# A change to a kernel

A Trainium2 kernel in raw Bass. Each change is traced through the code before it is run; then its result is given, and at the end why.

## The inputs

From the reference program:

~~~python
kernel_name = 'mk_adj_preln_d1_adj_512_03c6d8'
_drawn_inputs = setup_inputs
def setup_inputs(seed: int = 0):
    np.random.seed(seed)
    _w = jnp.asarray
    def _rec_inputs():
        import jax
        import jax.numpy as jnp
        _gk = jax.random.key(seed)
        x = 7.34e-05 + 1 * jax.random.normal(jax.random.fold_in(_gk, 1), (16, 1024, 512), jnp.float32)
        _w = (1.0 + jnp.arange(1024, dtype=jnp.float32)) ** -0.5
        _w = _w / _w.mean()
        _pij = jnp.clip(0.015625 * _w[:, None] * _w[None, :], 0.0, 1.0)
        _a = jax.random.uniform(jax.random.fold_in(_gk, 2), (1024, 1024)) < _pij
        _a = jnp.logical_or(_a, jnp.swapaxes(_a, -1, -2))
        _a = jnp.logical_or(_a, jnp.eye(1024, dtype=bool))
        _af = _a.astype(jnp.float32)
        adj = _af
        return x, adj
    x, adj = _rec_inputs()
    def _L0_gnn_setup():
        import jax, jax.numpy as jnp
        import numpy as np
        B, N, D, H = (16, 1025, 512, 8)
        LN_EPS = 1e-05
        def _make_mask(key, n):
            n_proto = n - 1
            adj = jax.random.bernoulli(key, 0.03, (n_proto, n_proto)).astype(jnp.float32)
            adj = jnp.clip(adj + adj.T + jnp.eye(n_proto, dtype=jnp.float32), 0.0, 1.0)
            mask = jnp.zeros((n, n), dtype=jnp.float32)
            mask = mask.at[0, :].set(1.0).at[:, 0].set(1.0)
            mask = mask.at[1:, 1:].set(adj)
            return mask
        key = jax.random.key(seed)
        ks = jax.random.split(key, 7)
        s = 1.0 / np.sqrt(D)
        return {'x': jax.random.normal(ks[0], (B, N, D), dtype=jnp.float32), 'w_qkv': jax.random.uniform(ks[1], (D, 3 * D), dtype=jnp.float32, minval=-s, maxval=s), 'w_proj': jax.random.uniform(ks[2], (D, D), dtype=jnp.float32, minval=-s, maxval=s), 'b_proj': jnp.zeros((D,), dtype=jnp.float32), 'ln_gamma': jnp.ones((D,), dtype=jnp.float32), 'ln_beta': jnp.zeros((D,), dtype=jnp.float32), 'attn_mask': _make_mask(ks[3], N)}
    _L0_gnn_all = _L0_gnn_setup()
    _L0_gnn_in = {k: v for k, v in _L0_gnn_all.items() if k in ('w_qkv', 'w_proj', 'b_proj', 'ln_gamma', 'ln_beta', )}
    del _L0_gnn_all
    return {
        "x": x,
        "adj": adj,
        "L0_gnn_w_qkv": _L0_gnn_in["w_qkv"],
        "L0_gnn_w_proj": _L0_gnn_in["w_proj"],
        "L0_gnn_b_proj": _L0_gnn_in["b_proj"],
        "L0_gnn_ln_gamma": _L0_gnn_in["ln_gamma"],
        "L0_gnn_ln_beta": _L0_gnn_in["ln_beta"],
    }
def setup_inputs(seed=0):
    import zlib
    import numpy as np
    out = dict(_drawn_inputs(seed))
    spreads = {'L0_gnn_b_proj': (0.0, 0.1), 'L0_gnn_ln_gamma': (1.0, 0.2), 'L0_gnn_ln_beta': (0.0, 0.1)}
    factors = {}
    for name, (base, spread) in spreads.items():
        noise = np.random.default_rng([zlib.crc32(name.encode()), seed]).standard_normal(out[name].shape)
        drawn = base * np.exp(spread * noise) if base else spread * noise
        out[name] = jnp.asarray(drawn.astype(out[name].dtype))
    for name, factor in factors.items():
        out[name] = (out[name] * factor).astype(out[name].dtype)
    return out
~~~

## The kernel

This version passes the check below. Parts that the changes do not touch are left out, as marked.

~~~python
# ... lines 1 to 3 stand in the diff
from concourse import mybir
P = 128
B, N, D = 16, 1024, 512
HEADS = 8
HD = D // HEADS
TILES = N // P
KT = D // P
PAIRS = HEADS // 2
CHUNKS = TILES // 2
SLOTS = PAIRS * TILES
# ... lines 14 to 17 left out
F16 = mybir.dt.float16
# ... lines 19 to 28 left out
H_SCALE_LOG2 = 8
W_TOP_LOG2 = 13
ATT_LOG2 = -8
OUT_OF_PSUM = 2.0 ** (ATT_LOG2 - H_SCALE_LOG2)
P_SCALE = 2.0 ** 14
# ... lines 34 to 40 stand in the diff
    (("qk", 3, 1), 0), (("qk", 3, 2), 0), (("qk", 3, 3), 0), (("v", 0, 0), 1),
    (("v", 0, 1), 1), (("qk", 0, 0), 1), (("qk", 0, 1), 1), (("v", 0, 2), 1),
    (("qk", 0, 2), 1), (("v", 0, 3), 1), (("proj", 0), 0), (("proj", 1), 0),
# ... lines 44 to 57 stand in the diff
    unit, of = SLOT[s]
# ... lines 59 to 71 stand in the diff
    with ExitStack() as ctx:
        def sb(name, shape, dt):
            return ctx.enter_context(nc.sbuf_tensor(name, shape, dt))
        def psum(name, shape, dt):
            return ctx.enter_context(nc.psum_tensor(name, shape, dt))
        def sem(name):
            return ctx.enter_context(nc.semaphore(name))
# ... lines 79 to 86 left out
        ident = sb("ident", [P, P], F32)
        ht = sb("ht", [P, 2, KT, N], F16)
        ht_hi, ht_lo = ht[:, 0], ht[:, 1]
        q_hi = sb("q_hi", [P, 2, N], F16)
        q_lo = sb("q_lo", [P, 2, N], F16)
        k_hi = sb("k_hi", [P, 2, N], F16)
        k_lo = sb("k_lo", [P, 2, N], F16)
# ... lines 94 to 108 stand in the diff
        inv_b = sb("inv_b", [P, 2, 2 * P], F32)
        o_f = sb("o_f", [P, 2, 2 * P], F32)
# ... lines 111 to 120 left out
        x_next = w_stage[:].rearrange("p k n -> p (k n)")[:, 0:TILES * D].rearrange("p (t n) -> p t n", t=TILES)
        h_rows = [h_first[:], *(x_next[:, t, :].bitcast(F16) for t in range(TILES - 1))]
        probs = (probs_even[:], w_stage[:].rearrange("p k n -> p (k n)")[:, TILES * D:].rearrange("p (h n) -> p h n", h=2))
# ... lines 124 to 130 left out
        clamped_bits = sb("clamped_bits", [P, 2], I32)
        w_scale = sb("w_scale", [P, 2], I32)
# ... lines 133 to 139 stand in the diff
        ps_o = psum("ps_o", [P, 2 * P], F32)
        ps_f = psum("ps_f", [P, HALF], F32)
        spare = [ps_f[:], *(ps_t[:, half].rearrange("p a n -> p (a n)") for half in range(2))]
        late = {2: ps_f[:], 3: ps_s[:, 0, 0:HALF], 4: ps_s[:, 0, HALF:N], 5: ps_s[:, 1, 0:HALF], 6: ps_s[:, 1, HALF:N],
# ... lines 144 to 150 left out
        x_next_loaded = [sem(f"x_next_loaded{half}") for half in range(2)]
# ... lines 152 to 157 left out
        consts_ready = sem("consts_ready")
        w_spread_out = sem("w_spread_out")
        w_prep = sem("w_prep")
        w_top_ready = sem("w_top_ready")
        w_max_ready = sem("w_max_ready")
        scale_ready = sem("scale_ready")
        w_high = sem("w_high")
        w_ready = sem("w_ready")
# ... lines 166 to 172 stand in the diff
        inv_out = sem("inv_out")
        inv_back = [sem(f"inv_back{c}") for c in range(2)]
        transposed = sem("transposed")
        pt_high = sem("pt_high")
        pt_ready = sem("pt_ready")
        heads_ready = sem("heads_ready")
# ... lines 179 to 193 left out
        h_turned = [sem(f"h_turned{t}") for t in range(TILES)]
# ... lines 195 to 206 left out
        def count(unit, b):
            if unit[0] in ("proj", "ht"):
                return b * TILES + unit[1] + 1
            if unit[0] == "qk":
                return (b * PAIRS + unit[1]) * 4 + unit[2] + 1
            return (b * 2 + unit[1]) * 4 + unit[2] + 1
        def since(eng, signal, n):
            if isinstance(n, int) and n <= 0:
                return
            eng.wait_ge(signal, n)
# ... lines 217 to 226 left out
        def run(batch):
            for b in range(B):
# ... lines 229 to 238 stand in the diff
                    sp.wait_ge(out_stored[r], 16 * stores(b, t - RING))
                elif b == 0:
                    sp.wait_ge(done["ht"], t + 1)
                else:
                    sp.wait_ge(out_stored[r], 16 * stores(b - 1, t + RING))
                sp.dma_start(xt[:, r, :], x_tiles[b * TILES + t]).then_inc(x_loaded[r], 16)
            def store(b, t):
                r = t % RING
                sp.wait_ge(out_ready, b * TILES + t + 1)
                sp.dma_start(out_tiles[b * TILES + t], xt[:, r, :]).then_inc(out_stored[r], 16)
            def turn_rows(b, t):
                sp.wait_ge(done["v"], count(("v", 1, 3), b - 1))
                sp.wait_ge(done["qk"], count(("qk", PAIRS - 1, 1 if t < TILES // 2 else 3), b - 1))
                sp.wait_ge(h_split, (b - 1) * TILES + t + 1)
# ... lines 253 to 258 stand in the diff
                sp.dma_start(inv_rows[n % 2].rearrange("r (block q) -> block r q", q=BLOCK),
                             inv_turned[:, n % 2, :]).then_inc(inv_out, 16)
            def spread_sums(n):
                sp.wait_ge(inv_out, 16 * (n + 1))
                rows = inv_rows[n % 2].rearrange("(h s) q -> h (s q)", s=2)
                since(sp, o_scaled, n - 1)
                for h in range(2):
                    sp.dma_start(inv_b[h * HD:(h + 1) * HD, n % 2, :],
                                 rows[h:h + 1, :].broadcast_to([HD, 2 * P])).then_inc(inv_back[n % 2], 16)
            def batch(b, first, last):
# ... lines 269 to 294 stand in the diff
            for k in range(KT):
                sp.dma_start(w_stage[:, k, :], w_rows[k]).then_inc(w_loaded[k], 16)
            sp.dma_start(x_first, x[0].rearrange("(t p) d -> p t d", p=P)[:, RING:TILES, :]).then_inc(x_first_loaded, 16)
            adj_rows = adj.rearrange("(t p) n -> p t n", p=P)
            for half in range(2):
                if half == 1:
                    sp.dma_start(wo_stage, w_proj.rearrange("(k p) n -> p k n", p=P)).then_inc(w_out_loaded, 16)
                tiles = slice(half * TILES // 2, (half + 1) * TILES // 2)
                sp.dma_start(adj_stage[:, tiles, :], adj_rows[:, tiles, :]).then_inc(adj_loaded[half], 16)
            for row, tile, signal in ((b_proj, bias_b, bias_loaded), (gamma, gamma_b, gamma_loaded),
# ... lines 305 to 311 stand in the diff
                sp.dma_start(out_tiles[(B - 1) * TILES + t], x_next[:, t, :]).then_inc(out_stored[t % RING], 16)
            for r in range(RING):
                sp.wait_ge(out_stored[r], 16 * stores(B - 1, RING + r))
        @block.tensor
        def _(pe):
            def scores(b, s):
                w, j = s // TILES, s % TILES
                a, rows = w % 2, slice(j * P, (j + 1) * P)
                if j == 0:
                    pe.wait_ge(read["qk"], (b * PAIRS + w) * 4 + 3)
                if j == TILES // 2:
                    pe.wait_ge(read["qk"], (b * PAIRS + w) * 4 + 4)
                since(pe, exp_ready, 2 * (b * SLOTS + s))
                for n in range(2):
                    keys = slice(n * HALF, (n + 1) * HALF)
                    for i, (q, k) in enumerate(((q_lo, k_hi), (q_hi, k_lo), (q_hi, k_hi))):
                        for h in range(2):
                            part = slice(h * HD, (h + 1) * HD)
# ... lines 330 to 349 stand in the diff
                    for ve, pe_ in ((1, 0), (0, 1), (0, 0)):
# ... lines 351 to 357 stand in the diff
            def values_of(b, s, first):
                part = (s + 1) % 2
# ... lines 360 to 364 left out
            def split_matmuls(dst, stationary, moving, tiles):
                for k in tiles:
                    for sa, mo in ((0, 1), (1, 0), (0, 0)):
                        last = nc.tensor.matmul(dst, stationary(k, sa), moving(k, mo), start=(k == 0 and mo == 1),
# ... lines 369 to 371 left out
            def do(unit, part, parts, b, before, bank):
# ... lines 373 to 375 left out
                if kind in ("qk", "v") and part == 0:
                    first_tile, tiles = (4 * (unit[2] // 2), 4) if kind == "qk" else (2 * unit[2], 2)
# ... lines 378 to 389 left out
                elif kind == "qk":
# ... lines 391 to 393 left out
                    last = split_matmuls(bank, lambda k, e: w_[e][:, k, col:col + P],
                                         lambda k, e: h_[e][:, k, rows], tiles)
                else:
                    _, half, i = unit
                    col = 2 * D + half * 2 * P
                    for e2 in range(2 * part // parts, 2 * (part + 1) // parts):
                        rows = slice((2 * i + e2) * P, (2 * i + e2 + 1) * P)
                        last = split_matmuls(bank[:, e2 * 2 * P:(e2 + 1) * 2 * P],
# ... lines 402 to 405 left out
            def h_transposes(b, t, tile, bank):
                pe.wait_ge(h_ready, b * TILES + t + 1)
                for k in range(KT):
                    last = nc.tensor.transpose(bank[:, k * P:(k + 1) * P], tile[:, k * P:(k + 1) * P], ident[:])
                last.then_inc(done["ht"], 1)
            def batch(b, first, last):
                before = (("ht", 6), 0) if first else (SLOT[SLOTS - 1][0], b - 1)
                for s in range(SLOTS):
                    g = b * SLOTS + s
                    behind = s > 0 or not first
                    here = unit_at(s, first, last)
                    if first and s == SLOTS - 2:
# ... lines 418 to 428 stand in the diff
                    if here:
                        before = (here[0], b + here[1])
            def spread_top(matrix):
                pe.wait_ge(w_top_ready, matrix + 1)
                nc.tensor.transpose(ps_o[:, 0:P], w_spread[:], ident[:]).then_inc(w_spread_out, 1)
# ... lines 434 to 440 left out
            for k in range(KT):
                pe.wait_ge(w_ready, k + 1)
                for i in range(2):
                    do(("qk", 0, i), k, KT, 0, None, spare_qk[i])
# ... lines 445 to 453 stand in the diff
            for part in range(2):
                values(B - 1, PAIRS - 1, CHUNKS - 1, part)
            for t in range(4, TILES):
                do(("proj", t), 0, 1, B - 1, (("proj", 2), B - 1) if t == 7 else None, late[t])
        @block.vector
        def _(dve):
            def invert_sums(n):
                dve.wait_ge(exp_ready, 4 * n + 4)
                nc.vector.reciprocal(inv_sum[:, n % 2, 0:4].rearrange("p (h s) -> p s h", h=2),
                                     row_sum[:, 2 * n % RING:2 * n % RING + 2, :]).then_inc(inverted, 1)
            def turn_sums(n):
# ... lines 465 to 478 stand in the diff
                dve.wait_ge(scores_ready, g + 1)
                carry_wait()
                nc.vector.tensor_tensor_reduce(ps_s[:, h, :], ps_s[:, h, :], mask[:, j, :], score_scale[:],
                                               HUGE, ALU.add, ALU.min, neg_max[:, h:h + 1]).then_inc(masked, 1)
            def scale_heads(n):
# ... lines 484 to 490 stand in the diff
                dve.wait_ge(high["ht"], b * TILES + t + 1)
                rows = slice(t * P, (t + 1) * P)
                nc.vector.scalar_tensor_tensor(
                    out=ht_lo[:, :, rows], in0=bank.rearrange("p (k n) -> p k n", k=KT),
                    scalar=2.0 ** H_SCALE_LOG2, in1=ht_hi[:, :, rows], op0=ALU.mult,
                    op1=ALU.subtract).then_inc(read["ht"], 1)
            def take(unit, b, bank):
# ... lines 498 to 505 left out
                elif kind == "qk":
                    _, pair, i = unit
                    to, of = (q_lo, q_hi) if i % 2 else (k_lo, k_hi)
# ... lines 509 to 520 left out
            def o_statistics(t, n):
                dve.wait_ge(read["proj"], n)
                nc.vector.bn_stats(o_st[:, t % 2, :], o_t[:, t % 2, :]).then_inc(o_stats, 1)
                dve.wait_ge(o_stats, n)
                carry_wait()
                nc.vector.bn_aggr(o_mv[:, t % 2, :], o_st[:, t % 2, :]).then_inc(o_moments, 1)
            def standardise(b, t):
                n = b * TILES + t + 1
                dve.wait_ge(o_dev, n)
                since(dve, out_ready, n - 2)
                nc.vector.tensor_scalar(norm_t[:, t % 2, :], o_t[:, t % 2, :], o_mv[:, t % 2, 0:1], o_aff[:, t % 2, 1:2],
                                        ALU.subtract, ALU.mult).then_inc(o_normed, 1)
# ... lines 533 to 536 left out
            def finish_late(t):
                n = (B - 1) * TILES + t + 1
                dve.wait_ge(o_moments, n)
                since(dve, out_ready, n - 2)
                nc.vector.scalar_tensor_tensor(
                    out=norm_t[:, t % 2, :], in0=o_t[:, t % 2, :], scalar=o_mv[:, t % 2, 0:1], in1=gamma_b[:],
                    op0=ALU.subtract, op1=ALU.mult).then_inc(o_normed, 1)
                dve.wait_ge(o_normed, n)
                dve.wait_ge(o_dev, n)
                dve.wait_ge(x_plus_o, n + 2)
                nc.vector.scalar_tensor_tensor(
                    out=x_next[:, t, :], in0=norm_t[:, t % 2, :], scalar=o_aff[:, t % 2, 1:2],
                    in1=x_next[:, t, :], op0=ALU.mult, op1=ALU.add).then_inc(out_ready, 1)
            def x_statistics(b, t):
                n = b * TILES + t + 1
                first = isinstance(b, int) and b == 0
                if first and t < RING:
                    dve.wait_ge(x_loaded[t], 16)
# ... lines 555 to 561 stand in the diff
                carry_wait()
                nc.vector.bn_aggr(x_mv[:, t % 2, :], x_st[:, t % 2, :]).then_inc(x_moments, 1)
# ... lines 564 to 594 stand in the diff
                        scale(1)
                    if first and s == 7:
# ... lines 597 to 610 left out
            def scale(matrix):
# ... lines 612 to 652 left out
            prep(nc.vector.tensor_scalar(
                product_bits[:, 0:1], clamped_bits[:, 0:1], 2.0,
                -float((127 + 2 * (W_TOP_LOG2 + ATT_LOG2) + ATT_LOG2_SCALE) << MANT), ALU.mult, ALU.add))
            prep(nc.vector.tensor_scalar(score_scale[:], product_bits[:, 0:1].bitcast(F32), -1.0, None, ALU.mult))
            for i in range(3):
# ... lines 658 to 671 stand in the diff
            finish_late(3)
            scale_heads(g // 2)
# ... lines 674 to 677 left out
        def _(act):
            def high_ht(b, t, bank):
                act.wait_ge(done["ht"], b * TILES + t + 1)
                rows = slice(t * P, (t + 1) * P)
                nc.scalar.activation(ht_hi[:, :, rows], bank.rearrange("p (k n) -> p k n", k=KT),
                                     ACT.Copy, scale=2.0 ** H_SCALE_LOG2).then_inc(high["ht"], 1)
            def high_v(unit, b, bank):
                _, half, i = unit
                act.wait_ge(done["v"], count(unit, b))
                nc.scalar.activation(v[:, half, 0, 2 * i:2 * i + 2, :], bank.rearrange("p (e n) -> p e n", e=2),
                                     ACT.Copy, scale=OUT_OF_PSUM).then_inc(high["v"], 1)
            def high_qk(unit, b, bank):
                _, pair, i = unit
                to = q_hi if i % 2 else k_hi
# ... lines 692 to 707 stand in the diff
                nc.scalar.activation(ot_hi[:, w, c * 2 * P:(c + 1) * 2 * P], o_f[:, n % 2, :],
                                     ACT.Copy).then_inc(ot_high, 1)
# ... lines 710 to 718 stand in the diff
                act.wait_ge(h_ready, n + TILES)
                if t:
                    act.wait_ge(h_split, n - 1)
                elif b > 1:
                    act.wait_ge(h_turned[0], 16 * (b - 1))
                nc.scalar.activation(h_rows[t][:, 0:D], x_next[:, t, :], ACT.Copy).then_inc(h_high, 1)
            def relu_norm(b, t):
                act.wait_ge(x_affine, b * TILES + t + 1)
                tile = ln_tile(t, isinstance(b, int) and b == 0)
                nc.scalar.activation(tile, tile, ACT.Relu,
                                     bias=x_aff[:, t % 2, 3:4], scale=x_aff[:, t % 2, 1:2]).then_inc(h_ready, 1)
# ... lines 730 to 750 stand in the diff
                        relu_norm(b + 1, STATS_AT[s - 1])
                    if first and s == 6:
                        act.wait_ge(scale_ready, 2)
                        nc.scalar.activation(wo_hi[:], wo_stage, ACT.Copy,
                                             scale=w_scale[:, 1:2].bitcast(F32)).then_inc(w_high, 1)
# ... lines 756 to 764 left out
            for k in range(KT):
                nc.scalar.activation(w_hi[:, k, :], w_stage[:, k, :], ACT.Copy,
                                     scale=w_scale[:, 0:1].bitcast(F32)).then_inc(w_high, 1)
                if k + 1 < KT:
                    high_ht(0, KT + k + 1, spare[(KT + k + 1) % len(spare)])
                if KT + k + 2 < TILES:
# ... lines 771 to 780 stand in the diff
        def _(pool):
            def x_scale_and_shift(b, t):
                n, a = b * TILES + t + 1, t % 2
                pool.wait_ge(x_moments, n)
                since(pool, h_ready, n - 2)
                nc.gpsimd.tensor_tensor(x_aff[:, a, 0:1], x_mv[:, a, 1:2], eps[:], ALU.add).then_inc(x_var, 1)
                nc.gpsimd.tensor_tensor(x_aff[:, a, 2:3], x_mv[:, a, 0:1], minus_one[:], ALU.mult).then_inc(x_neg, 1)
                pool.wait_ge(x_var, n)
                nc.gpsimd.tensor_tensor(x_aff[:, a, 1:2], x_aff[:, a, 0:1], minus_half[:], ALU.pow).then_inc(x_dev, 1)
                pool.wait_ge(x_neg, n)
                pool.wait_ge(x_dev, n)
                if b:
                    nc.gpsimd.tensor_tensor(x_aff[:, a, 1:2], x_aff[:, a, 1:2], h_scale[:], ALU.mult).then_inc(x_grown, 1)
                    pool.wait_ge(x_grown, n - TILES)
                nc.gpsimd.tensor_tensor(x_aff[:, a, 3:4], x_aff[:, a, 2:3], x_aff[:, a, 1:2],
                                        ALU.mult).then_inc(x_affine, 1)
# ... lines 797 to 800 left out
            def reciprocal_deviation(b, t):
                n, a = b * TILES + t + 1, t % 2
                pool.wait_ge(o_moments, n)
                nc.gpsimd.tensor_tensor(o_aff[:, a, 0:1], o_mv[:, a, 1:2], eps[:], ALU.add).then_inc(o_var, 1)
                pool.wait_ge(o_var, n)
                nc.gpsimd.tensor_tensor(o_aff[:, a, 1:2], o_aff[:, a, 0:1], minus_half[:], ALU.pow).then_inc(o_dev, 1)
# ... lines 807 to 810 left out
            def low_heads(n):
# ... lines 812 to 814 left out
                nc.gpsimd.tensor_tensor(ot_lo[:, w, rows], o_f[:, n % 2, :], ot_hi[:, w, rows],
                                        ALU.subtract).then_inc(ot_ready, 1)
            def low_rows(b, t):
                n = (b - 1) * TILES + t + 1
# ... lines 819 to 827 stand in the diff
                reciprocal_deviation(B - 1, t)
            def finish(b, t):
                n, r = b * TILES + t + 1, t % RING
                pool.wait_ge(o_normed, n)
                nc.gpsimd.tensor_tensor(norm_t[:, t % 2, :], norm_t[:, t % 2, :], gamma_b[:], ALU.mult).then_inc(o_gamma, 1)
                pool.wait_ge(o_gamma, n)
                pool.wait_ge(x_plus_o, n + 2)
                nc.gpsimd.tensor_tensor(xt[:, r, :], xt[:, r, :], norm_t[:, t % 2, :], ALU.add).then_inc(out_ready, 1)
# ... lines 836 to 863 stand in the diff
            nc.gpsimd.memset(inv_sum[:], 0.0).then_inc(sums_cleared, 1)
# ... lines 865 to 871 stand in the diff
                pool.wait_ge(adj_loaded[j // (TILES // 2)], 16)
                nc.gpsimd.tensor_scalar(mask[:, j, :], adj_stage[:, j, :], 0.0, MASKED, ALU.is_equal,
                                        ALU.mult).then_inc(mask_ready, 1)
# ... lines 875 to 880 stand in the diff
            begin_late(3)
            low_heads(B * SLOTS // 2 - 1)
# ... lines 883 to 898 left out
~~~

## The check

Each version is built for the chip and then run in the instruction-level simulator with its race detector on. The run must end, and the outputs must be finite and agree with the reference within bounds. A version can fail by a data race, a semaphore race, a deadlock, NaN or inf, wrong values, a read of memory that it has not written, or a refusal by the build. The simulator fills memory that was never written with NaN and refuses most reads of bytes that still belong to an earlier tile.

## Change 1, to the kernel above

~~~diff
--- before.py
+++ after.py
@@ -1,3 +1,4 @@
+import math
 from contextlib import ExitStack
 import numpy as np
 import concourse.bass as bass
@@ -34,7 +35,7 @@
 MANT = 23
 SLOT = (
     (("proj", 2), -1), (("qk", 0, 3), 0), (("proj", 3), -1), (("qk", 1, 0), 0),
-    (("proj", 4), -1), (("qk", 1, 1), 0), (("proj", 5), -1), (("qk", 1, 2), 0),
+    (("proj", 4), -1), (("qk", 1, 1), 0), (("qk", 1, 2), 0), (("proj", 5), -1),
     (("proj", 6), -1), (("qk", 1, 3), 0), (("proj", 7), -1), (("qk", 2, 0), 0),
     (("qk", 2, 1), 0), (("qk", 2, 2), 0), (("qk", 2, 3), 0), (("v", 1, 0), 0),
     (("v", 1, 1), 0), (("v", 1, 2), 0), (("v", 1, 3), 0), (("qk", 3, 0), 0),
@@ -44,14 +45,16 @@
 )
 assert len(SLOT) == SLOTS
 FIRST = (
-    (("v", 0, 0), 0), (("v", 0, 1), 0), (("v", 0, 2), 0), (("qk", 0, 3), 0), (("v", 0, 3), 0),
+    (("v", 0, 0), 0), (("v", 0, 1), 0), (("qk", 0, 3), 0), (("v", 0, 2), 0), (("v", 0, 3), 0),
     (("qk", 1, 0), 0), (("qk", 1, 1), 0), (("qk", 1, 2), 0), None, (("qk", 1, 3), 0), None,
 )
-SPLIT_AT = {14 + t: t for t in range(TILES)}
+STATS_AT = {6: 0, 12: 1, 13: 2, 14: 3, 15: 4, 16: 5, 17: 6, 18: 7}
+SPLIT_AT = {10: 0, 17: 1, 18: 2, 19: 3, 20: 4, 21: 5, 22: 6, 23: 7}
 TURN_AT = {21: (0, 1), 22: (2, 3), 23: (4,), 24: (5,), 25: (6,), 26: (7,)}
-STATS_AT = {12 + t: t for t in range(TILES)}
-LOAD_AT = {22: (0, 0), 23: (1, 0), 24: (2, 0), 25: (3, 0), 2: (4, -1), 4: (5, -1), 5: (6, -1), 7: (7, -1)}
-STORE_AT = {1: 0, 2: 1, 3: 2, 5: 3, 7: 4, 9: 5, 11: 6, 13: 7}
+BETA_AT = {12 + t: t for t in range(TILES)}
+NEXT_AT = {1 + t: t for t in range(TILES)}
+LOAD_AT = {22: (0, 0), 24: (1, 0), 26: (2, 0), 28: (3, 0), 4: (4, -1), 5: (5, -1), 7: (6, -1), 9: (7, -1)}
+STORE_AT = {3: 0, 4: 1, 5: 2, 7: 3, 9: 4, 12: 5, 13: 6, 15: 7}
 def unit_at(s, first, last):
     if first and s < len(FIRST):
         return FIRST[s]
@@ -59,13 +62,16 @@
     if last and of > 0:
         return None
     return unit, of
-def unit_before(s, first, last):
-    if s:
-        return unit_at(s - 1, first, last)
+def unit_ago(s, slots, first, last):
+    if s >= slots:
+        return unit_at(s - slots, first, last)
     if first:
         return None
-    unit, of = SLOT[SLOTS - 1]
+    unit, of = SLOT[SLOTS + s - slots]
     return unit, of - 1
+def proj_ago(s, slots, first, last):
+    unit = unit_ago(s, slots, first, last)
+    return (unit[0][1], unit[1]) if unit and unit[0][0] == "proj" else None
 def build(nc, x, adj, w_qkv, w_proj, b_proj, gamma, beta, out):
     x_tiles = x.rearrange("b (t p) d -> (b t) p d", p=P)
     out_tiles = out.rearrange("b (t p) d -> (b t) p d", p=P)
@@ -94,15 +100,18 @@
         v = sb("v", [P, 2, 2, TILES, 2 * P], F16)
         probs_even = sb("probs_even", [P, 2, N], F32)
         pt = sb("pt", [P, 2, 2, 2, TILES, 2 * P], F16)
+        p_half = sb("p_half", [P, 2, 2, N], F16)
         ot_hi = sb("ot_hi", [P, PAIRS, N], F16)
         ot_lo = sb("ot_lo", [P, PAIRS, N], F16)
         xt = sb("xt", [P, RING, D], F32)
         o_t = sb("o_t", [P, 2, D], F32)
         h_first = sb("h_first", [P, 2 * D], F16)
         h_scale = sb("h_scale", [P, 1], F32)
-        extra = sb("extra", [P, 7168], F16)
         norm_t = sb("norm_t", [P, 2, D], F32)
         neg_max = sb("neg_max", [P, 2], F32)
+        grown_max = sb("grown_max", [P, 2], F32)
+        log_scale = sb("log_scale", [P, 1], F32)
+        heads_scale = sb("heads_scale", [P, 1], F32)
         row_sum = sb("row_sum", [P, RING, 2], F32)
         inv_sum = sb("inv_sum", [P, 2, BLOCK], F32)
         inv_turned = sb("inv_turned", [P, 2, BLOCK], F32)
@@ -133,7 +142,7 @@
         product_bits = sb("product_bits", [P, 2], I32)
         score_scale = sb("score_scale", [P, 1], F32)
         proj_scale = sb("proj_scale", [P, 1], I32)
-        adj_stage = pt[:].rearrange("p a e h t n -> p (a e h t n)").bitcast(F32).rearrange("p (t n) -> p t n", t=TILES)
+        adj_stage = pt[:].rearrange("p c h e t n -> p (c h e t n)").bitcast(F32).rearrange("p (t n) -> p t n", t=TILES)
         inv_rows = nc.dram_tensor("inv_rows", (2, BLOCK, P), F32).ap()
         ps_s = psum("ps_s", [P, 2, N], F32)
         ps_t = psum("ps_t", [P, 2, 4, P], F32)
@@ -166,7 +175,11 @@
         mask_ready = sem("mask_ready")
         scores_ready = sem("scores_ready")
         masked = sem("masked")
+        max_grown = sem("max_grown")
         exp_ready = sem("exp_ready")
+        p_high = sem("p_high")
+        p_split = sem("p_split")
+        p_turned = [[sem(f"p_turned{e}{a}") for a in range(2)] for e in range(2)]
         sums_cleared = sem("sums_cleared")
         inverted = sem("inverted")
         inv_in_rows = sem("inv_in_rows")
@@ -229,10 +242,9 @@
                 batch(b, b == 0, b == B - 1)
         @block.sync
         def _(sp):
-            def load_x_next(b, half):
-                tiles = slice(half * TILES // 2, (half + 1) * TILES // 2)
-                x_rows = x[b].rearrange("(t p) d -> p t d", p=P)
-                sp.dma_start(x_next[:, tiles, :], x_rows[:, tiles, :]).then_inc(x_next_loaded[half], 16)
+            def load_x_next(b, t):
+                x_rows = x[b].rearrange("(t p) d -> t p d", p=P)
+                sp.dma_start(x_next[:, t, :], x_rows[t]).then_inc(x_next_loaded[t // (TILES // 2)], 16)
             def load_res(b, t):
                 r = t % RING
                 if t >= RING:
@@ -253,6 +265,14 @@
                 rows = slice(t * P, (t + 1) * P)
                 sp.dma_start(ht[:].rearrange("p e k n -> p (e k) n")[:, :, rows], h_rows[t],
                              transpose=True).then_inc(h_turned[t], 16)
+            def turn_probs(g, e):
+                n, a = g // 2, g % 2
+                sp.wait_ge(p_split if e else p_high, g + 1)
+                if n < 2:
+                    sp.wait_ge(mask_ready, TILES // 2 * (n + 1))
+                since(sp, heads_ready, n - 1)
+                sp.dma_start(pt[:, n % 2, 0, e, :, a * P:(a + 1) * P], p_half[:, a, e, :],
+                             transpose=True).then_inc(p_turned[e][a], 16)
             def send_sums(n):
                 sp.wait_ge(inv_in_rows, n + 1)
                 since(sp, inv_back[n % 2], 32 * (n // 2))
@@ -269,26 +289,30 @@
                 if first:
                     sp.wait_ge(w_ready, KT)
                 for s in range(SLOTS):
+                    g = b * SLOTS + s
+                    n = g // 2 - 1
+                    if g:
+                        turn_probs(g - 1, 0)
+                    if n >= 0 and s % 2 == 0:
+                        send_sums(n)
+                    if n >= 0 and s % 2 == 1:
+                        spread_sums(n)
+                    if g:
+                        turn_probs(g - 1, 1)
+                    if s in TURN_AT and not last:
+                        for t in TURN_AT[s]:
+                            turn_rows(b + 1, t)
+                    if s == 1 and not first:
+                        for t in range(TILES):
+                            sp.wait_ge(h_turned[t], 16 * b)
+                    if s in NEXT_AT:
+                        load_x_next(b if last else b + 1, NEXT_AT[s])
                     if s in STORE_AT and not first:
                         store(b - 1, STORE_AT[s])
                     if s in LOAD_AT:
                         t, of = LOAD_AT[s]
                         if not (first and of < 0 or last and of == 0):
                             load_res(b + of, t)
-                    if s == 2:
-                        if not first:
-                            for t in range(TILES):
-                                sp.wait_ge(h_turned[t], 16 * b)
-                        for half in range(2):
-                            load_x_next(b if last else b + 1, half)
-                    n = (b * SLOTS + s) // 2 - 1
-                    if n >= 0 and s % 2 == 1:
-                        spread_sums(n)
-                    if s in TURN_AT and not last:
-                        for t in TURN_AT[s]:
-                            turn_rows(b + 1, t)
-                    if n >= 0 and s % 2 == 0:
-                        send_sums(n)
             for t in range(RING):
                 sp.dma_start(xt[:, t, :], x_tiles[t]).then_inc(x_loaded[t], 16)
             w_rows = w_qkv.rearrange("(k p) n -> k p n", p=P)
@@ -305,7 +329,9 @@
                                       (beta, beta_b, beta_loaded)):
                 sp.dma_start(tile[:], row.rearrange("(a n) -> a n", a=1).broadcast_to([P, D])).then_inc(signal, 16)
             run(batch)
+            turn_probs(B * SLOTS - 1, 0)
             send_sums(B * SLOTS // 2 - 1)
+            turn_probs(B * SLOTS - 1, 1)
             spread_sums(B * SLOTS // 2 - 1)
             for t in range(TILES):
                 sp.wait_ge(out_ready, (B - 1) * TILES + t + 1)
@@ -330,20 +356,24 @@
                             last = nc.tensor.matmul(ps_s[:, h, keys], q[part, a, rows], k[part, a, keys],
                                                     start=(i == 0), stop=(i == 2))
                 last.then_inc(scores_ready, 1)
-            def transposes(g, h):
-                m = 2 * g + h
-                pe.wait_ge(exp_ready, m + 1)
+            def transposes(g):
+                pe.wait_ge(exp_ready, 2 * g + 2)
                 for half in range(2):
-                    since(pe, pt_ready, 2 * m - 1 + half)
+                    since(pe, pt_ready, 2 * g - 1 + half)
                     for i in range(4):
                         t = half * 4 + i
-                        last = nc.tensor.transpose(ps_t[:, half, i, :], probs[g % 2][:, h, t * P:(t + 1) * P], ident[:])
+                        last = nc.tensor.transpose(ps_t[:, half, i, :], probs[g % 2][:, 1, t * P:(t + 1) * P], ident[:])
                     last.then_inc(transposed, 1)
             def values(b, w, c, part):
                 n = (b * PAIRS + w) * CHUNKS + c
                 if part == 0:
-                    pe.wait_ge(pt_ready, 8 * (n + 1))
+                    pe.wait_ge(pt_ready, 4 * (n + 1))
+                    for e in range(2):
+                        for a in range(2):
+                            pe.wait_ge(p_turned[e][a], 16 * (n + 1))
                     since(pe, o_scaled, n)
+                    if n == 0:
+                        pe.wait_ge(w_max_ready, 2)
                 if c == 0 and w % 2 == 0:
                     pe.wait_ge(read["v"], (b * 2 + w // 2) * 4 + 2 * part + 2)
                 for t in range(4 * part, 4 * part + 4):
@@ -351,7 +381,7 @@
                         for h in range(2):
                             col = (w % 2) * P + h * HD
                             last = nc.tensor.matmul(ps_o[h * HD:(h + 1) * HD, :], v[:, w // 2, ve, t, col:col + HD],
-                                                    pt[:, c % 2, pe_, h, t, :], start=(t == 0 and ve == 1),
+                                                    pt[:, c % 2, h, pe_, t, :], start=(t == 0 and ve == 1),
                                                     stop=(t == TILES - 1 and ve == pe_))
                 if part == 1:
                     last.then_inc(heads_ready, 1)
@@ -418,11 +448,9 @@
                         pe.wait_ge(w_ready, KT + 1)
                     scores(b, s)
                     if behind:
-                        transposes(g - 1, 0)
+                        transposes(g - 1)
                     if here:
                         do(here[0], 0, 1, b + here[1], before, ps_f[:])
-                    if behind:
-                        transposes(g - 1, 1)
                     if first and s == 2:
                         spread_top(1)
                     values_of(b, s, first)
@@ -445,9 +473,8 @@
             do(("qk", 0, 2), 0, 1, 0, None, spare_qk[2])
             run(batch)
             g = B * SLOTS - 1
-            transposes(g, 0)
+            transposes(g)
             do(("proj", 2), 0, 1, B - 1, (("proj", 1), B - 1), late[2])
-            transposes(g, 1)
             values(B - 1, PAIRS - 1, CHUNKS - 2, 1)
             pe.wait_ge(exp_ready, 2 * B * SLOTS)
             do(("proj", 3), 0, 1, B - 1, None, late[3])
@@ -465,14 +492,14 @@
                 dve.wait_ge(inverted, n + 1)
                 since(dve, inv_out, 16 * (n - 1))
                 nc.vector.transpose(inv_turned[:, n % 2, :], inv_sum[:, n % 2, :]).then_inc(inv_in_rows, 1)
-            def low_transposed(g, h, j, chunk):
-                c, col = j // 2 % 2, j % 2 * P
+            def low_transposed(g):
+                c, col = g // 2 % 2, g % 2 * P
                 for half in range(2):
                     tiles = slice(half * 4, half * 4 + 4)
-                    dve.wait_ge(pt_high, 2 * (2 * g + h) + half + 1)
+                    dve.wait_ge(pt_high, 2 * g + half + 1)
                     nc.vector.scalar_tensor_tensor(
-                        out=pt[:, c, 1, h, tiles, col:col + P], in0=ps_t[:, half, :, :], scalar=P_SCALE,
-                        in1=pt[:, c, 0, h, tiles, col:col + P], op0=ALU.mult, op1=ALU.subtract).then_inc(pt_ready, 1)
+                        out=pt[:, c, 1, 1, tiles, col:col + P], in0=ps_t[:, half, :, :], scalar=P_SCALE,
+                        in1=pt[:, c, 1, 0, tiles, col:col + P], op0=ALU.mult, op1=ALU.subtract).then_inc(pt_ready, 1)
             def mask_and_max(g, h, j, first_window):
                 if first_window and h == 0:
                     dve.wait_ge(mask_ready, j + 1)
@@ -484,7 +511,7 @@
                 dve.wait_ge(heads_ready, n + 1)
                 dve.wait_ge(inv_back[n % 2], 32 * (n // 2 + 1))
                 since(dve, ot_ready, n - 1)
-                nc.vector.scalar_tensor_tensor(out=o_f[:, n % 2, :], in0=ps_o[:], scalar=1.0 / P_SCALE,
+                nc.vector.scalar_tensor_tensor(out=o_f[:, n % 2, :], in0=ps_o[:], scalar=heads_scale[:],
                                                in1=inv_b[:, n % 2, :], op0=ALU.mult,
                                                op1=ALU.mult).then_inc(o_scaled, 1)
             def low_ht(b, t, bank):
@@ -555,7 +582,7 @@
                 elif first:
                     dve.wait_ge(x_first_loaded, 16)
                 else:
-                    dve.wait_ge(x_next_loaded[t // (TILES // 2)], 16 * b)
+                    dve.wait_ge(x_next_loaded[t // (TILES // 2)], 16 * (TILES // 2) * (b - 1) + 16 * (t % (TILES // 2) + 1))
                 since(dve, x_affine, n - 2)
                 nc.vector.bn_stats(x_st[:, t % 2, :], ln_tile(t, first)).then_inc(x_stats, 1)
                 dve.wait_ge(x_stats, n)
@@ -564,31 +591,25 @@
             def batch(b, first, last):
                 for s in range(SLOTS):
                     g = b * SLOTS + s
-                    here, prior = unit_at(s, first, last), unit_before(s, first, last)
-                    behind = s > 0 or not first
-                    j, chunk = (s - 1) % TILES, b * (SLOTS // 2) + (s - 1) // 2
+                    here = unit_at(s, first, last)
+                    prior, two_ago = proj_ago(s, 1, first, last), proj_ago(s, 2, first, last)
                     if s % 2 and g >= 5:
                         scale_heads((g - 5) // 2)
+                    if s % 2 == 0 and g >= 2:
+                        invert_sums(g // 2 - 1)
+                        turn_sums(g // 2 - 1)
                     mask_and_max(g, 0, s % TILES, first and s < TILES)
-                    if behind:
-                        low_transposed(g - 1, 0, j, chunk)
                     mask_and_max(g, 1, s % TILES, first and s < TILES)
+                    if g:
+                        low_transposed(g - 1)
+                    if two_ago:
+                        standardise(b + two_ago[1], two_ago[0])
+                    if prior:
+                        o_statistics(prior[0], (b + prior[1]) * TILES + prior[0] + 1)
+                    if s in STATS_AT and not last:
+                        x_statistics(b + 1, STATS_AT[s])
                     if here:
                         take(here[0], b + here[1], ps_f[:])
-                    if here and here[0][0] == "proj":
-                        o_statistics(here[0][1], count(here[0], b + here[1]))
-                    if last and prior and prior[0] == ("proj", 0):
-                        finish_late(0)
-                    elif prior and prior[0][0] == "proj":
-                        standardise(b + prior[1], prior[0][1])
-                    if s in STATS_AT and not last:
-                        x_statistics(b + 1, STATS_AT[s])
-                    if s % 2 == 0 and g >= 2:
-                        invert_sums(g // 2 - 1)
-                    if behind:
-                        low_transposed(g - 1, 1, j, chunk)
-                    if s % 2 == 0 and g >= 2:
-                        turn_sums(g // 2 - 1)
                     if first and s == 1:
                         spread_largest(1, wo_stage.rearrange("p k n -> p (k n)"))
                     if first and s == 2:
@@ -658,14 +679,16 @@
                 take(("qk", 0, i), 0, spare_qk[i])
             dve.wait_ge(bias_loaded, 16)
             dve.wait_ge(sums_cleared, 1)
+            dve.wait_ge(consts_ready, 7)
             run(batch)
             g = B * SLOTS - 1
             invert_sums(g // 2)
             turn_sums(g // 2)
-            low_transposed(g, 0, TILES - 1, g // 2)
+            low_transposed(g)
+            o_statistics(1, (B - 1) * TILES + 2)
+            finish_late(0)
             finish_late(1)
             take_late(2)
-            low_transposed(g, 1, TILES - 1, g // 2)
             scale_heads(g // 2 - 1)
             finish_late(2)
             take_late(3)
@@ -692,16 +715,24 @@
                 rows = slice(i // 2 * HALF, (i // 2 + 1) * HALF)
                 act.wait_ge(done["qk"], count(unit, b))
                 nc.scalar.activation(to[:, pair % 2, rows], bank, ACT.Copy, scale=OUT_OF_PSUM).then_inc(high["qk"], 1)
-            def copy_transposed(g, h, j, chunk):
-                if j % 2 == 0 and h == 0:
-                    since(act, heads_ready, chunk - 1)
-                    if isinstance(chunk, int) and chunk < 2:
-                        act.wait_ge(mask_ready, TILES // 2 * (chunk + 1))
-                c, col = j // 2 % 2, j % 2 * P
+            def copy_transposed(g):
+                n, col = g // 2, g % 2 * P
+                if g % 2 == 0:
+                    since(act, heads_ready, n - 1)
+                if n < 2:
+                    act.wait_ge(mask_ready, TILES // 2 * (n + 1))
                 for half in range(2):
-                    act.wait_ge(transposed, 2 * (2 * g + h) + half + 1)
-                    nc.scalar.activation(pt[:, c, 0, h, half * 4:half * 4 + 4, col:col + P], ps_t[:, half, :, :],
+                    act.wait_ge(transposed, 2 * g + half + 1)
+                    nc.scalar.activation(pt[:, n % 2, 1, 0, half * 4:half * 4 + 4, col:col + P], ps_t[:, half, :, :],
                                          ACT.Copy, scale=P_SCALE).then_inc(pt_high, 1)
+            def grow_max(g):
+                act.wait_ge(masked, 2 * g + 1)
+                nc.scalar.activation(grown_max[:, g % 2:g % 2 + 1], neg_max[:, 0:1], ACT.Identity,
+                                     bias=log_scale[:]).then_inc(max_grown, 1)
+            def high_probs(g):
+                act.wait_ge(exp_ready, 2 * g + 1)
+                since(act, p_turned[0][g % 2], 16 * (g // 2))
+                nc.scalar.activation(p_half[:, g % 2, 0, :], probs[g % 2][:, 0, :], ACT.Copy).then_inc(p_high, 1)
             def high_heads(n):
                 w, c = n // CHUNKS % PAIRS, n % CHUNKS
                 act.wait_ge(o_scaled, n + 1)
@@ -710,9 +741,13 @@
             def exponential(g, h):
                 m = 2 * g + h
                 act.wait_ge(masked, m + 1)
-                since(act, transposed, 2 * (m - 4) + 2)
+                if h == 0:
+                    act.wait_ge(max_grown, g + 1)
+                    since(act, p_split, g - 1)
+                else:
+                    since(act, transposed, 2 * (g - 1))
                 nc.scalar.activation(probs[g % 2][:, h, :], ps_s[:, h, :], ACT.Exp,
-                                     bias=neg_max[:, h:h + 1], scale=-1.0,
+                                     bias=neg_max[:, 1:2] if h else grown_max[:, g % 2:g % 2 + 1], scale=-1.0,
                                      accum_out=row_sum[:, g % RING, h:h + 1]).then_inc(exp_ready, 1)
             def high_rows(b, t):
                 n = (b - 1) * TILES + t + 1
@@ -730,21 +765,19 @@
             def batch(b, first, last):
                 for s in range(SLOTS):
                     g = b * SLOTS + s
-                    behind = s > 0 or not first
-                    j, chunk = (s - 1) % TILES, b * (SLOTS // 2) + (s - 1) // 2
                     if s % 2 and g >= 5:
                         high_heads((g - 5) // 2)
-                    if behind:
-                        copy_transposed(g - 1, 0, j, chunk)
-                    exponential(g, 0)
+                    if g:
+                        copy_transposed(g - 1)
+                    grow_max(g)
+                    for h in range(2):
+                        exponential(g, h)
                     here = unit_at(s, first, last)
                     if here and here[0][0] == "qk":
                         high_qk(here[0], b + here[1], ps_f[:])
                     if here and here[0][0] == "v":
                         high_v(here[0], b + here[1], ps_f[:])
-                    exponential(g, 1)
-                    if behind:
-                        copy_transposed(g - 1, 1, j, chunk)
+                    high_probs(g)
                     if s in SPLIT_AT and not last:
                         high_rows(b + 1, SPLIT_AT[s])
                     if s - 1 in STATS_AT and not last:
@@ -771,10 +804,10 @@
                     relu_norm(0, KT + k + 2)
             for i in range(3):
                 high_qk(("qk", 0, i), 0, spare_qk[i])
+            act.wait_ge(consts_ready, 7)
             run(batch)
             g = B * SLOTS - 1
-            for h in range(2):
-                copy_transposed(g, h, TILES - 1, g // 2)
+            copy_transposed(g)
             for n in (g // 2 - 1, g // 2):
                 high_heads(n)
         @block.gpsimd
@@ -819,9 +852,13 @@
                 pool.wait_ge(h_high, n)
                 nc.gpsimd.tensor_tensor(h_rows[t][:, D:2 * D], x_next[:, t, :], h_rows[t][:, 0:D],
                                         ALU.subtract).then_inc(h_split, 1)
+            def low_probs(g):
+                pool.wait_ge(p_high, g + 1)
+                since(pool, p_turned[1][g % 2], 16 * (g // 2))
+                nc.gpsimd.tensor_tensor(p_half[:, g % 2, 1, :], probs[g % 2][:, 0, :], p_half[:, g % 2, 0, :],
+                                        ALU.subtract).then_inc(p_split, 1)
             def begin(b, t):
                 add_beta(b, t)
-                reciprocal_deviation(b, t)
                 add_o(b * TILES + t + 1, xt[:, t % RING, :], t % 2)
             def begin_late(t):
                 add_o((B - 1) * TILES + t + 1, x_next[:, t, :], t % 2)
@@ -836,28 +873,33 @@
             def batch(b, first, last):
                 for s in range(SLOTS):
                     g = b * SLOTS + s
+                    prior, two_ago, four_ago = (proj_ago(s, slots, first, last) for slots in (1, 2, 4))
+                    if g:
+                        low_probs(g - 1)
                     if s % 2 and g >= 5:
                         low_heads((g - 5) // 2)
-                    prior = unit_before(s, first, last)
-                    two_ago = unit_before(s - 1, first, last) if s else None if first else (SLOT[SLOTS - 2][0], -1)
-                    if last and prior and prior[0] == ("proj", 0):
+                    if two_ago:
+                        reciprocal_deviation(b + two_ago[1], two_ago[0])
+                    if s - 1 in STATS_AT and not last:
+                        x_scale_and_shift(b + 1, STATS_AT[s - 1])
+                    if s - 1 in SPLIT_AT and not last:
+                        low_rows(b + 1, SPLIT_AT[s - 1])
+                    if last and prior == (0, 0):
                         begin_late(0)
-                    elif prior and prior[0][0] == "proj":
-                        begin(b + prior[1], prior[0][1])
-                    if two_ago and two_ago[0][0] == "proj":
-                        finish(b + two_ago[1], two_ago[0][1])
-                    if s in STATS_AT and not last:
-                        x_scale_and_shift(b + 1, STATS_AT[s])
-                    if s in SPLIT_AT and not last:
-                        low_rows(b + 1, SPLIT_AT[s])
-                    if s in STATS_AT and last:
-                        t = STATS_AT[s]
-                        pool.wait_ge(x_next_loaded[t // (TILES // 2)], 16 * B)
+                    elif prior:
+                        begin(b + prior[1], prior[0])
+                    if four_ago:
+                        finish(b + four_ago[1], four_ago[0])
+                    if s in BETA_AT and last:
+                        t = BETA_AT[s]
+                        pool.wait_ge(x_next_loaded[t // (TILES // 2)],
+                                     16 * (TILES // 2) * (B - 1) + 16 * (t % (TILES // 2) + 1))
                         nc.gpsimd.tensor_tensor(x_next[:, t, :], x_next[:, t, :], beta_b[:],
                                                 ALU.add).then_inc(x_plus_beta, 1)
             nc.gpsimd.memset(ident[:], 0.0).then_inc(zeroed, 1)
             for tile, value in ((minus_half, -0.5), (minus_one, -1.0), (eps, EPS),
-                                (h_scale, 2.0 ** H_SCALE_LOG2)):
+                                (h_scale, 2.0 ** H_SCALE_LOG2), (log_scale, math.log(P_SCALE)),
+                                (heads_scale, 1.0 / P_SCALE)):
                 nc.gpsimd.memset(tile[:], value).then_inc(consts_ready, 1)
             for a in range(2):
                 nc.gpsimd.memset(o_t[:, a, :], 0.0).then_inc(x_plus_o, 1)
@@ -865,7 +907,8 @@
             pool.wait_ge(zeroed, 1)
             nc.gpsimd.affine_select(out=ident[:], in_=ident[:], compare_op=ALU.not_equal, fill=1.0, base=0,
                                     pattern=[[-1, P]], channel_multiplier=1).then_inc(ident_ready, 1)
-            pool.wait_ge(consts_ready, 4)
+            pool.wait_ge(consts_ready, 6)
+            nc.gpsimd.memset(heads_scale[0:HD], 1.0).then_inc(consts_ready, 1)
             for t in range(TILES):
                 x_scale_and_shift(0, t)
             for j in range(TILES):
@@ -875,6 +918,7 @@
             pool.wait_ge(beta_loaded, 16)
             pool.wait_ge(gamma_loaded, 16)
             run(batch)
+            low_probs(B * SLOTS - 1)
             begin_late(1)
             begin_late(2)
             low_heads(B * SLOTS // 2 - 2)
~~~

### Trace

1. Hunks in order.
- Tables: `SLOT` swaps proj 5 with qk (1,2); `FIRST` is reordered; `STATS_AT`, `SPLIT_AT`, `LOAD_AT` and `STORE_AT` change; `BETA_AT` and `NEXT_AT` are new; `unit_ago` and `proj_ago` replace `unit_before`.
- Buffers: `p_half`, `grown_max`, `log_scale`, `heads_scale` are added and `extra` is removed. `adj_stage` follows the renamed `pt` axes (c, h, e, t, n).
- Semaphores: `max_grown`, `p_high`, `p_split`, `p_turned[e][a]`.
- SP: `load_x_next` is per tile on `x_next_loaded[t // 4]`; `turn_probs` is new; the slot body is reordered.
- PE: only head 1 is transposed through `ps_t`; `values` waits on `p_turned` and `w_max_ready`.
- DVE: `low_transposed` handles head 1 only; `scale_heads` uses `heads_scale`; the `x_next_loaded` wait, the slot order and the tail change.
- ACT: `copy_transposed`, `grow_max`, `high_probs` and the `exponential` waits.
- Pool: `low_probs`, deviation two slots later, finish four slots later, two more constants and a partial memset.

2. Space. `extra` gave 14336 bytes per partition. `p_half` takes 2*2*1024*2 = 8192, and the other new tiles take a few bytes. The total falls. Uses of `extra` in left-out lines cannot be seen.

3. Can `turn_probs` overwrite `adj_stage`? `pt` holds 32768 bytes per partition, and c = 0 covers the first 16384, which is adj tiles 0..3. For n = 0 the wait is `mask_ready` 4, for n = 1 it is 8. Both cover the bytes written. The ACT copies of head 1 carry the same waits.

4. Reuse of `pt`: at g = 4, n = 2, SP waits `heads_ready` 1, the end of chunk 0, which also used c = 0. PE does part 1 of chunk (g-4)/2 at an even slot, so chunk 0 ends in PE slot 4. SP issues `turn_probs(4, 0)` in slot 5. PE slot 4 needs only the turns of g = 0 and 1, so there is no cycle.

5. Are `p_turned` counts ambiguous? `high_probs(2)` waits `p_turned[0][0]` at 16 before it raises `p_high` to 3, and SP needs `p_high` 3 for `turn_probs(2, 0)`. One transfer at a time is in flight on that semaphore. `low_probs` does the same for e = 1. At the last g, 511, the wait is 16*255, again the previous transfer of that slot. All transposes come from SP, so the Trainium skill's warning (DMA: Bandwidth & Descriptors) about two transposing streams does not apply.

6. `probs` reuse: `exponential(g, 0)` waits `p_split` g-1, so `low_probs(g-2)` is finished, and that one followed `p_high`. `exponential(g, 1)` waits `transposed` 2(g-1), so `transposes(g-2)` is finished. At g = 2 these values are 1 and 2, reached in Pool slot 1 and PE slot 1. Nothing circular.

7. Scales. Head 0 gets exp plus log(2^14), so values reach 16384 and fit fp16. Its row sum carries 2^14 too, so partitions 0..63 need 1.0. Head 1 keeps `P_SCALE` in the copy and needs 1/2^14. `heads_scale` is filled, waited to 6, then `heads_scale[0:HD]` becomes 1.0 and the count reaches 7. DVE and ACT wait 7 before `run`. Values agree.

8. `neg_max[:, 0:1]` is read by `grow_max(g)`. The next write needs `scores_ready` g+2, and those scores wait `exp_ready` 2g+2; the exponentials waited `max_grown`. Ordered.

9. Projection timing. Proj 5, 6 and 7 sit at slots 7, 8 and 10. They are standardised at 9, 10, 12 and finished at 11, 12, 14. Standardising 7 at slot 12 needs finish 5 from slot 11. Stores fall at 12, 13, 15. Loads of tiles 4..7 at 4, 5, 7, 9 follow the stores of 0..3 at 3, 4, 5, 7. In batch 15, proj 0 is measured in slot 31 and `begin_late(0)` runs in Pool's slot 31; tile 1 is measured after `run`. No loop appears.

10. `x_next` overwrite: in slot 1 SP waits `h_turned[t]` at 16*b for all t before `load_x_next` of tile 0. In batch 0 it waited `w_ready` KT, which guards the `w_stage` bytes beneath. The old contents are finished with.

11. Arrival of `x_next`. The issue is now
`sp.dma_start(x_next[:, t, :], x_rows[t]).then_inc(x_next_loaded[t // (TILES // 2)], 16)`.
In batch 0, tiles 0, 1, 2, 3 go out in slots 1, 2, 3, 4, all on `x_next_loaded[0]`. Is anything waiting for one to complete before the next is issued? The SP lines between them wait on `p_high`, `p_split`, `mask_ready`, `inv_in_rows` and `inv_out`. None waits on `x_next_loaded`. Several can be in flight together.

12. The reader in DVE slot 6 for batch 1, t = 0 waits
`16 * (TILES // 2) * (b - 1) + 16 * (t % (TILES // 2) + 1)` = 16, then runs `bn_stats` on tile 0. The Trainium skill (DMA: Bandwidth & Descriptors) says that each DMA raises its count by up to 16 single steps from engines finishing independently, that completion is not FIFO for an issuing engine, and that two DMAs in flight on one semaphore make an intermediate multiple of 16 ambiguous. If both were still in flight, 16 could be made of, say, 12 steps of tile 0 and 4 of tile 1. The gap of slots makes that unlikely in time.

13. A middle trip: b = 8, t = 2 waits 64*7 + 48 = 496, although all four tiles contribute to the 512. Only t = 3 waits for the group's full total. The upper half repeats it: tiles 4..7 go out in slots 5..8 and waits of 16, 32, 48 above the base follow from slot 15. In the last batch Pool's `BETA_AT` waits, with base 64*15, take the same partial counts. The replaced code had one DMA per half per batch, where a multiple of 16 was a full total.

14. Across batches: does the base 64*(b-1) hold? The t = 3 wait reached it, and that reader's results precede the transposes waited for in slot 1. So any ambiguity would lie within a batch's group of four.

15. Weighing. Buffer reuse, scales and progress close in the printed lines. The likely fault is the partial count on `x_next_loaded`: the wait for 16 in batch 0, slot 6. A race detector should report the semaphore first, with a data race on `x_next` tile 0 as the lesser alternative. A pass remains possible if same-queue transfers are taken as ordered.

Verdict before the run: it fails with a semaphore race (chance of passing: 14 in 100).

### Result

The version passed the check. It also gave the right result on a Trainium2 chip.

## Why change 1 passed

A near version failed with a data race:

~~~text
PsumBankConflict: PSUM bank conflict (core 0): PE WRITE(ps_o) and the earlier DVE READ(ps_o) both use PSUM bank 6, partitions 0-31, and nothing orders them: the earlier instruction is DVE instruction #67 and engine PE is only synchronized with DVE instructions through #66.
Prior Instruction I-42209 : DVE TensorReduce wait:S[w_spread_out]>=2 out=[dt.float32@w_all_set+1:[[2, 128], [1, 1]]] in=[dt.float32@ps_o_set:[[256, 128], [1, 128]]] op=AluOpType.max axis=AxisListType.X  update:S[w_max_ready]++1
[cut]
~~~

From that version to this one:

~~~diff
--- before.py
+++ after.py
@@ -52,4 +52,5 @@
 SPLIT_AT = {10: 0, 17: 1, 18: 2, 19: 3, 20: 4, 21: 5, 22: 6, 23: 7}
 TURN_AT = {21: (0, 1), 22: (2, 3), 23: (4,), 24: (5,), 25: (6,), 26: (7,)}
+BETA_AT = {12 + t: t for t in range(TILES)}
 NEXT_AT = {1 + t: t for t in range(TILES)}
 LOAD_AT = {22: (0, 0), 24: (1, 0), 26: (2, 0), 28: (3, 0), 4: (4, -1), 5: (5, -1), 7: (6, -1), 9: (7, -1)}
@@ -372,4 +373,6 @@
                             pe.wait_ge(p_turned[e][a], 16 * (n + 1))
                     since(pe, o_scaled, n)
+                    if n == 0:
+                        pe.wait_ge(w_max_ready, 2)
                 if c == 0 and w % 2 == 0:
                     pe.wait_ge(read["v"], (b * 2 + w // 2) * 4 + 2 * part + 2)
@@ -677,4 +680,5 @@
             dve.wait_ge(bias_loaded, 16)
             dve.wait_ge(sums_cleared, 1)
+            dve.wait_ge(consts_ready, 7)
             run(batch)
             g = B * SLOTS - 1
@@ -801,4 +805,5 @@
             for i in range(3):
                 high_qk(("qk", 0, i), 0, spare_qk[i])
+            act.wait_ge(consts_ready, 7)
             run(batch)
             g = B * SLOTS - 1
@@ -886,6 +891,6 @@
                     if four_ago:
                         finish(b + four_ago[1], four_ago[0])
-                    if s in STATS_AT and last:
-                        t = STATS_AT[s]
+                    if s in BETA_AT and last:
+                        t = BETA_AT[s]
                         pool.wait_ge(x_next_loaded[t // (TILES // 2)],
                                      16 * (TILES // 2) * (B - 1) + 16 * (t % (TILES // 2) + 1))
~~~

The easiest place to break was bank `ps_o`. In the first batch `spread_top(1)` puts a transpose there in slot 2. In the near version a DVE TensorReduce waiting for `w_spread_out`>=2 reads `ps_o`, and a PE write that nothing orders follows. The write is likely the first `values` matmul, in PE slot 3.

In the kernel before the change, slot 3's `transposes(g - 1, 1)` needed `pt_ready` 9. That comes from DVE slot 3, after the slot-2 spread, so the order was incidental. Now `transposes(2)` needs only 3 and 4, `values` needs `4 * (n + 1)` = 4, and `low_transposed(1)` supplies that in DVE slot 2, ahead of the spread block. The message fits: the reduce is DVE #67, PE is synchronized through #66.

The passing version adds `if n == 0:` with `pe.wait_ge(w_max_ready, 2)`; the message shows that same reduce raising `w_max_ready`. The PSUM skill page calls such a bank overlap a hardware error.

The checker accepted the partial counts on `x_next_loaded`, and the chip run was right. Which checker rule accepts them is not printed.

The trace in hindsight. Step 15 and the verdict went wrong as a forecast. They took the page's warning about two transfers in flight on one semaphore and assumed the checker reports it: "A race detector should report the semaphore first". It did not. The waits on `16 * (t % (TILES // 2) + 1)` stand in the passing version. One correct chip run does not by itself prove such waits sound.

The place never visited is `ps_o` in the first batch. Step 1 names the `w_max_ready` wait and no later step tests it. Comparing the old need, `2 * m - 1 + half` with m = 5, so 9, against the new `2 * g - 1 + half` with g = 2, so 3, would have shown that the order with the slot-2 spread was lost and that the new wait restores it.

To carry over. When a change lowers the counts that a matmul stream waits for, recheck each one-off user of the same PSUM bank and find the wait that now orders it. A DMA-semaphore hazard from a skill page is not by itself a forecast that this checker will report it.
